# A change to a kernel

A Trainium2 kernel in raw Bass. Each change is traced through the code before it is run; then its result is given, and at the end why.

## The inputs

From the reference program:

~~~python
kernel_name = 'mk_decoder_postln_d1_seqx_r8_6d6fa4'
~~~

The reference program's inputs, by name, type and shape:

~~~text
x: float32 [32, 128, 128]
ctx_1024: float32 [32, 128, 128]
L0_attn_qkv_w: float32 [384, 128]
L0_attn_qkv_b: float32 [384]
L0_attn_out_w: float32 [128, 128]
L0_attn_out_b: float32 [128]
L0_xattn_W_proj: float32 [128, 128]
L0_xattn_b_proj: float32 [128]
L0_ffn_wg: float32 [128, 8]
L0_ffn_W1: float32 [8, 128, 512]
L0_ffn_b1: float32 [8, 512]
L0_ffn_W2: float32 [8, 512, 128]
L0_ffn_b2: float32 [8, 128]
~~~

## The kernel

This version passes the check below. Parts that the changes do not touch are left out, as marked.

~~~python
from contextlib import ExitStack
import concourse.bass as bass
from concourse import mybir
F32 = mybir.dt.float32
F32R = mybir.dt.float32r
BF16 = mybir.dt.bfloat16
U32 = mybir.dt.uint32
ALU = mybir.AluOpType
ACT = mybir.ActivationFunctionType
AX_X = mybir.AxisListType.X
P = 128
UNROLL = 4
FEATURE_EPS = 1e-6
DEN_EPS = 1e-6
LN_EPS = 1e-5
MASKED = -1e30
WINDOW = 64
HALVES = 4
ACT_JOBS = ([("s1", a, 1) for a in range(4)] + [("kx2", 0, 1), ("qx2", 0, 2)] + [("s2t", a, 3) for a in range(4)]
            + [("pv1", 0, 1), ("qx", 0, 0), ("kx", 0, 0), ("pv2", 0, 3), ("qm", 0, 2)])
DVE_JOBS = [("xT", 0, 0), ("qkv", 0, 0), ("x2T", 0, 4), ("lg", 0, 4), ("rk", 0, 4), ("y1", 0, 1),
            ("y1T", 0, 1), ("y2", 0, 3), ("o1", 0, 1), ("y2T", 0, 3), ("o2", 0, 3)]
class Step:
    def __init__(self, n, i=None, batches=32):
        self.n, self.i, self.batches = n, i, batches
    def has(self, lag):
        return 0 <= self.n - lag < self.batches
    def lin(self, value, per_step):
        return value if self.i is None else self.i * (per_step * UNROLL) + value
    def batch(self, lag):
        return self.lin(self.n - lag, 1)
    def slot(self, lag, ring):
        return (self.n - lag) % ring
    def upto(self, lag, per_batch=1, back=0, extra=0):
        if self.n - lag - back < 0:
            return None
        return self.lin((self.n - lag - back + 1) * per_batch + extra, per_batch)
    def landed(self, lag, per_batch, ring, back=0):
        if self.n - lag - back < 0:
            return None
        return self.lin(per_batch * ((self.n - lag - back) // ring + 1), per_batch // ring)
    def job(self, jobs, name, u, lag, back=0):
        at = [k for k, j in enumerate(jobs) if j[0] == name and j[1] == u][0]
        step = self.n - lag - back + jobs[at][2]
        if self.n - lag - back < 0:
            return None
        return self.lin(step * len(jobs) + at + 1, len(jobs))
class Seq:
    def __init__(self, eng, sem, per_step, behind):
        self.eng, self.sem, self.n, self.per_step, self.i, self.behind = eng, sem, 0, per_step, None, behind
    def mark(self, ins):
        self.n += 1
        ins.then_inc(self.sem, 1)
        return self.n
    def wait(self, alone=False):
        n = self.n if self.i is None else self.i * (self.per_step * UNROLL) + self.n
        wait(self.eng, self.sem, n, self.behind if alone else None)
def wait(eng, sem, value, behind=None):
    if sem is None or value is None or (isinstance(value, int) and value <= 0):
        return
    eng.wait_ge(sem, value)
    if behind is not None and not isinstance(value, int):
        eng.sem_inc(behind, 1)
def decoder(nc, x, ctx_in, qkv_w, qkv_b, out_w, out_b, proj_w, proj_b, wg, W1, b1, W2, b2, out):
    B, T, D = x.shape
    E, _, F = W1.shape
    HD = 8
    H = D // HD
    G = P // (HALVES * HD)
    NA = H // G
    VW = HALVES * HD
    SPREAD = 16 * G
    LOADED = 32
    N = B * T
    CAP = int(N / E * 1.25) + 1
    ET = -(-CAP // P)
    ER = -(-CAP // ET)
    CAPP = ER * ET
    TRASH = E * CAPP
    FC = F // P
    HALF = CAPP // 2
    LAST = 4
    LOOP = (2 * UNROLL, B)
    SCALE = float(HD) ** -0.5
    BIG = 1e6
    assert T == P and D == P and CAPP % 2 == 0 and B % UNROLL == 0
    buf = nc.dram_tensor("expert_in", [TRASH, D], F32, kind="Internal").ap()
    ybuf = nc.dram_tensor("expert_out", [TRASH + 1, D], F32, kind="Internal").ap()
    ctx = ExitStack()
    with ctx:
        def sb(name, shape, dt=F32):
            return ctx.enter_context(nc.sbuf_tensor(name, shape, dt))
        def ring(name, n, shape, dt=F32):
            return [sb(f"{name}{k}", shape, dt) for k in range(n)]
        def sem(name):
            return ctx.enter_context(nc.semaphore(name))
        act_bank = [ctx.enter_context(nc.psum_tensor(f"act_bank{k}", [P, 512], F32)) for k in range(4)]
        max_bank = [ctx.enter_context(nc.psum_tensor(f"max_bank{k}", [P, 512], F32)) for k in range(2)]
        dve_bank = [ctx.enter_context(nc.psum_tensor(f"dve_bank{k}", [P, 512], F32)) for k in range(2)]
        ident = sb("ident", [P, P])
# ... lines 101 to 109 left out
        woT = sb("woT", [P, D])
        wpT = sb("wpT", [P, D])
# ... lines 112 to 116 left out
        projb = sb("projb", [P, D])
        b2b = sb("b2b", [P, E, D])
        X = ring("X", 4, [P, D])
        C = ring("C", 4, [P, D])
        xb = ring("xb", 2, [P, D])
# ... lines 122 to 125 left out
        QX = ring("QX", 2, [P, H, HALVES, HD], F32R)
        KX = ring("KX", 2, [P, H, HALVES, HD], F32R)
        QT = ring("QT", 2, [P, NA, P], F32R)
        KT = ring("KT", 2, [P, NA, P], F32R)
        QE = ring("QE", 2, [P, G, NA, P], F32R)
        SC = NA * G * P
# ... lines 132 to 135 left out
        den1 = sb("den1", [P, H])
        rden1 = sb("rden1", [P, H])
        y1 = ring("y1", 2, [P, H, HD])
        y1T = ring("y1T", 2, [P, P])
        r1 = sb("r1", [P, D])
        st1 = sb("st1", [P, 6])
        mv1 = sb("mv1", [P, 2])
        ve1 = sb("ve1", [P, 1])
        rs1 = sb("rs1", [P, 1])
        x1 = ring("x1", 2, [P, D])
        x1b = ring("x1b", 4, [P, D])
        QX2 = ring("QX2", 2, [P, H, HALVES, HD], F32R)
        KX2 = ring("KX2", 2, [P, H, HALVES, HD], F32R)
# ... lines 149 to 154 left out
        QME = ring("QME", 2, [P, G, NA, P], F32R)
        yx2 = sb("yx2", [P, NA, P])
        rden2 = sb("rden2", [P, H])
        y2 = ring("y2", 2, [P, H, HD])
        y2T = ring("y2T", 2, [P, P])
        r2 = sb("r2", [P, D])
        st2 = sb("st2", [P, 6])
        mv2 = sb("mv2", [P, 2])
        ve2 = sb("ve2", [P, 1])
        rs2 = sb("rs2", [P, 1])
        x2 = ring("x2", 4, [P, D])
        x2T = ring("x2T", 2, [P, P])
        x2_all = sb("x2_all", [P, B, D])
        lg = ring("lg", 2, [P, E])
        lmax = sb("lmax", [P, 1])
        nlmax = ring("nlmax", 2, [P, 1])
        lexp = sb("lexp", [P, E])
        esum = ring("esum", 2, [P, 1])
# ... lines 173 to 190 left out
        EB = ring("EB", 2, [ER, ET, D])
        def late(at, rows, d0, d1):
            end = at + 2 * d0 * d1
            assert end <= 4 * SC
            return [arena[0:rows, at + k * d0 * d1:at + (k + 1) * d0 * d1].rearrange("p (a b) -> p a b", a=d0)
                    for k in range(2)], end
# ... lines 197 to 199 left out
        GR = 4
# ... lines 201 to 214 left out
        act_full = sem("act_full")
# ... lines 216 to 218 left out
        dve_full = sem("dve_full")
        dve_done = sem("dve_done")
        causal = sem("causal")
        xb_ready = sem("xb_ready")
        qkx_ready = sem("qkx_ready")
        kx2_ready = sem("kx2_ready")
        v2_ready = sem("v2_ready")
        spread_zero = sem("spread_zero")
        qe_in = [sem(f"qe_in{k}") for k in range(2)]
        ke_in = [sem(f"ke_in{k}") for k in range(2)]
        qme_in = [sem(f"qme_in{k}") for k in range(2)]
        qx2_ready = sem("qx2_ready")
        qm_ready = sem("qm_ready")
        var1_ready = sem("var1_ready")
        rstd1_ready = sem("rstd1_ready")
        x1_ready = sem("x1_ready")
        x1b_ready = sem("x1b_ready")
        var2_ready = sem("var2_ready")
        rstd2_ready = sem("rstd2_ready")
        x2_ready = sem("x2_ready")
        x2_kept = sem("x2_kept")
        logits_ready = sem("logits_ready")
        esum_ready = sem("esum_ready")
        oh_ready = sem("oh_ready")
        slot_ready = sem("slot_ready")
        scattered = [sem(f"scattered{k}") for k in range(4)]
# ... lines 245 to 255 left out
        passed = sem("passed")
# ... lines 257 to 263 left out
        CONSTS = 15
        COMB = 3 * GR
        NW = 14
        block = ctx.enter_context(nc.Block())
        def act_slot(s, name, u, lag):
            at = [k for k, j in enumerate(ACT_JOBS) if j[0] == name and j[1] == u][0]
            return act_bank[(s.n * len(ACT_JOBS) + at) % 4]
        def dve_slot(s, name):
            at = [k for k, j in enumerate(DVE_JOBS) if j[0] == name][0]
            return dve_bank[(s.n * len(DVE_JOBS) + at) % 2]
        def lag_of(jobs, name):
            return [j[2] for j in jobs if j[0] == name][0]
        def run(eng, step, loop_end=LOOP[1]):
            for n in range(LOOP[0]):
                step(Step(n))
            with eng.Fori(0, (loop_end - LOOP[0]) // UNROLL) as i:
                for k in range(UNROLL):
                    step(Step(LOOP[0] + k, i))
            for n in range(loop_end, B + LAST):
                step(Step(n))
        def run_own(eng, own, step):
            for n in range(LOOP[0]):
                step(Step(n))
            start = own.n
            with eng.Fori(0, (LOOP[1] - LOOP[0]) // UNROLL) as i:
                own.i = i
                for k in range(UNROLL):
                    step(Step(LOOP[0] + k, i))
            assert own.n - start == own.per_step * UNROLL, (own.n - start, own.per_step)
            own.i = None
            own.n = start + own.per_step * (LOOP[1] - LOOP[0])
            for n in range(LOOP[1], B + LAST):
                step(Step(n))
        @block.sync
        def _(sp):
            def load_batch(b, k):
                sp.dma_start(X[k][:], x[b]).then_inc(x_in[k], 16)
                sp.dma_start(C[k][:], ctx_in[b]).then_inc(x_in[k], 16)
# ... lines 302 to 324 left out
            def spread(s, copy, src, landing, rows):
                for j in range(G):
                    part = slice(VW * j, VW * j + rows)
                    sp.dma_start(copy[part, j].bitcast(F32), src[part].bitcast(F32)).then_inc(landing, 16)
            def step(s):
                if s.has(1):
                    k = s.slot(1, 2)
                    wait(sp, act_done, s.job(ACT_JOBS, "kx2", 0, 1), passed)
                    wait(sp, max_full, s.upto(1, NA, 2), passed)
                    spread(s, KE2[k], KT2[s.slot(1, 4)], ke_in[k], 3 * HD)
                if s.n >= 1 and (s.i is not None or s.n + 3 < B):
                    k = s.slot(-3, 4)
                    wait(sp, dve_full, s.job(DVE_JOBS, "xT", 0, 1), passed)
                    wait(sp, xb_ready, s.upto(1), passed)
                    wait(sp, kx2_ready, s.upto(1), passed)
                    wait(sp, v2_ready, s.upto(1), passed)
                    if s.i is None:
                        load_batch(s.n + 3, k)
                    else:
                        b = s.batch(-3)
                        sp.dma_start(X[k][:], x[bass.ds(b, 1)].rearrange("o t d -> (o t) d")).then_inc(x_in[k], 16)
                        sp.dma_start(C[k][:], ctx_in[bass.ds(b, 1)].rearrange("o t d -> (o t) d")).then_inc(x_in[k], 16)
                if s.has(0):
                    k = s.slot(0, 2)
                    wait(sp, act_done, s.job(ACT_JOBS, "qx", 0, 0), passed)
                    wait(sp, act_full, s.job(ACT_JOBS, "s1", NA - 1, 0, 2), passed)
                    spread(s, QE[k], QT[k], qe_in[k], VW)
                if s.has(2):
                    k = s.slot(2, 2)
                    wait(sp, act_done, s.job(ACT_JOBS, "qm", 0, 2), passed)
                    wait(sp, act_full, s.job(ACT_JOBS, "s2t", NA - 1, 2, 2), passed)
                    spread(s, QME[k], QM2[k], qme_in[k], VW)
            sp.wait_ge(spread_zero, 1)
            run(sp, step, B - UNROLL)
            def expert_rows(e, k, i):
                src = buf[e * CAPP:(e + 1) * CAPP, :] if i is None else buf[bass.ds(i * (2 * CAPP) + k * CAPP, CAPP), :]
                sp.dma_start(EB[k][:], src.rearrange("(c p) d -> p c d", p=ER)).then_inc(eb_in[k], 16)
            def expert_weights(e, k, i):
                w1 = W1[e] if i is None else W1[bass.ds(i * 2 + k, 1)].rearrange("o d f -> (o d) f")
                w2 = W2[e:e + 1] if i is None else W2[bass.ds(i * 2 + k, 1)]
                sp.dma_start(w1_sb[k][:], w1).then_inc(w_in[k], 16)
                sp.dma_start(w2_sb[k][:], w2.rearrange("o (c p) d -> p (o c) d", p=P)).then_inc(w_in[k], 16)
# ... lines 367 to 372 left out
            def store_y(k, i):
                wait(sp, y_done, i * (2 * ET) + (k + 1) * ET + 1, passed)
                dst = ybuf[bass.ds(i * (2 * CAPP) + k * CAPP, CAPP), :]
                sp.dma_start(dst.rearrange("(c p) d -> p c d", p=ER), yE[k][:]).then_inc(ye_out[k], 16)
# ... lines 377 to 399 left out
        def _(pool):
# ... lines 401 to 436 left out
            own = Seq(pool, pool_own, 2, passed)
            def heads(ap):
                return ap.rearrange("p (h d) -> p h d", d=HD)
            def twice(ap):
                return ap.unsqueeze(2).broadcast_to([P, H, 2, HD])
            def step(s):
                if s.has(1):
                    kx, c = KX2[s.slot(1, 2)], heads(C[s.slot(1, 4)][:])
                    wait(pool, act_full, s.job(ACT_JOBS, "kx2", 0, 1, 2), passed)
                    own.mark(g.tensor_copy(kx[:, :, 0:3:2, :], twice(c)))
                    own.wait()
                    g.tensor_tensor(kx[:, :, 1, :], c, kx[:, :, 0, :].bitcast(F32), ALU.subtract).then_inc(kx2_ready, 1)
                if s.has(1):
                    for a in range(NA):
                        wait(pool, act_done, s.job(ACT_JOBS, "s1", a, 1), passed)
                        sc = A1[s.slot(1, 2)][:, a]
                        g.affine_select(out=sc, in_=sc, compare_op=ALU.is_ge, fill=0.0, base=0,
                                        pattern=[[0, G], [1, P]], channel_multiplier=-1).then_inc(causal, 1)
                if s.has(0):
                    k = s.slot(0, 4)
                    wait(pool, x_in[k], s.landed(0, LOADED, 4), passed)
                    wait(pool, var1_ready, s.upto(0, 1, 2), passed)
                    g.tensor_tensor(xb[s.slot(0, 2)][:], X[k][:], outb[:], ALU.add).then_inc(xb_ready, 1)
                if s.has(2):
                    qx = QX2[s.slot(2, 2)][:, :, 3, :]
                    m = mx[s.slot(2, 2)][:].unsqueeze(2)
                    wait(pool, max_done, s.upto(2, NA), passed)
                    wait(pool, act_full, s.job(ACT_JOBS, "qx2", 0, 2), passed)
                    own.mark(g.tensor_copy(qx[:, :, 0:1], m))
                    own.wait()
                    g.tensor_tensor(qx[:, :, 1:2], m, qx[:, :, 0:1].bitcast(F32), ALU.subtract).then_inc(qm_ready, 1)
                if s.has(4):
                    k = s.slot(4, 4)
                    wait(pool, x2_ready, s.upto(4), passed)
                    wait(pool, slot_ready, s.upto(4), passed)
                    if s.n == 4:
                        pool.wait_ge(zeros_out, 16 * 5)
                    g.indirect_dma_start(out=buf, out_offset=bass.IndirectOffsetOnAxis(ap=sidx[k][:], axis=0),
                                         in_=x2[k][:], in_offset=None, bounds_check=TRASH - 1,
                                         oob_is_err=False).then_inc(scattered[k], 16)
                if s.has(1):
                    wait(pool, var1_ready, s.upto(1), passed)
                    g.tensor_tensor(rs1[:], ve1[:], minus_half[:, 0:1], ALU.pow).then_inc(rstd1_ready, 1)
                if s.has(1):
                    wait(pool, x1_ready, s.upto(1), passed)
                    wait(pool, var2_ready, s.upto(1, 1, 4), passed)
                    g.tensor_tensor(x1b[s.slot(1, 4)][:], x1[s.slot(1, 2)][:], projb[:], ALU.add).then_inc(x1b_ready, 1)
                if s.has(3):
                    wait(pool, var2_ready, s.upto(3), passed)
                    g.tensor_tensor(rs2[:], ve2[:], minus_half[:, 0:1], ALU.pow).then_inc(rstd2_ready, 1)
            run_own(pool, own, step)
            pool.wait_ge(zeros_out, 16 * 5)
            for k in range(2):
                pool.wait_ge(ye_out[k], 16 * (E // 2) + 16)
# ... lines 491 to 505 left out
        def _(pe):
# ... lines 507 to 513 left out
            def act_take(s, name, u=0):
                at = [k for k, j in enumerate(ACT_JOBS) if j[0] == name and j[1] == u][0]
                n = s.n * len(ACT_JOBS) + at
                if n >= 4:
                    wait(pe, act_done, s.lin(n - 3, len(ACT_JOBS)))
                return act_bank[n % 4]
            def dve_take(s, name):
                at = [k for k, j in enumerate(DVE_JOBS) if j[0] == name][0]
                n = s.n * len(DVE_JOBS) + at
                if n >= 2:
                    wait(pe, dve_done, s.lin(n - 1, len(DVE_JOBS)))
                return dve_bank[n % 2]
            def transposed(s, name, src, lag, ready, value):
                if not s.has(lag):
                    pe.drain().then_inc(act_full, 1)
                    return
                bank = act_take(s, name)
                wait(pe, ready, value)
                for a in range(NA):
                    mm = pe.transpose(bank[:, a * P:(a + 1) * P],
                                      src[:, a * G:(a + 1) * G].rearrange("p j c d -> p (j c d)").bitcast(F32), ident[:])
                mm.then_inc(act_full, 1)
            def small(s, name, lag):
                if not s.has(lag):
                    pe.drain().then_inc(dve_full, 1)
                    return None
                return dve_take(s, name)
            def weighted(s, name, lag, scores, V):
                if not s.has(lag):
                    pe.drain().then_inc(act_full, 1)
                    return
                bank = act_take(s, name)
                for a in range(NA):
                    if name == "pv1":
                        wait(pe, causal, s.upto(lag, NA, 0, a + 1 - NA))
                    else:
                        wait(pe, act_done, s.job(ACT_JOBS, "s2t", a, lag))
                    for j in range(G):
                        mm = pe.matmul(bank[VW * j:VW * (j + 1), a * P:(a + 1) * P], V[:, a * G + j, :],
                                       scores[:, a, j, :], start=True, stop=True, tile_position=(0, VW * j))
                mm.then_inc(act_full, 1)
            def turned(s, name, lag, src, product):
                bank = small(s, name, lag)
                if bank is None:
                    return
                wait(pe, act_done, s.job(ACT_JOBS, product, 0, lag))
                for a in range(NA):
                    mm = pe.transpose(bank[:, a * P:(a + 1) * P], src[:, a, :], ident[:])
                mm.then_inc(dve_full, 1)
            def step(s):
# ... lines 564 to 588 left out
                for a in range(NA):
# ... lines 590 to 594 left out
                    if a == 0:
                        wait(pe, act_done, s.job(ACT_JOBS, "kx2", 0, 3))
                        wait(pe, qme_in[s.slot(3, 2)], s.landed(3, SPREAD, 2))
                    pe.matmul(bank[:], KT2[s.slot(3, 4)][:, a, :], QME[s.slot(3, 2)][:, :, a, :],
                              start=False, stop=True).then_inc(act_full, 1)
                bank = small(s, "lg", 4)
                if bank is not None:
                    wait(pe, dve_done, s.job(DVE_JOBS, "x2T", 0, 4))
                    pe.matmul(bank[:, 0:E], x2T[s.slot(4, 2)][:], wg_sb[:], start=True, stop=True).then_inc(dve_full, 1)
                if s.has(2):
                    for a in range(NA):
# ... lines 606 to 616 left out
                if bank is not None:
                    wait(pe, oh_ready, s.upto(4))
                    pe.matmul(bank[:, 0:E], upto_t[:], oh[s.slot(4, 2)][:], start=True, stop=True)
                    pe.matmul(bank[:, E:2 * E], onesb[:], oh[s.slot(4, 2)][:], start=True, stop=True).then_inc(dve_full, 1)
                transposed(s, "qx", QX[s.slot(0, 2)], 0, qkx_ready, s.upto(0))
                transposed(s, "kx", KX[s.slot(0, 2)], 0, qkx_ready, s.upto(0))
                if s.has(3):
                    wait(pe, v2_ready, s.upto(3))
                weighted(s, "pv2", 3, P2[s.slot(3, 2)], V2[s.slot(3, 4)])
                turned(s, "y1", 1, yx1, "pv1")
                transposed(s, "qm", QX2[s.slot(2, 2)], 2, qm_ready, s.upto(2))
                bank = small(s, "y1T", 1)
                if bank is not None:
                    wait(pe, dve_done, s.job(DVE_JOBS, "y1", 0, 1))
                    pe.transpose(bank[:, 0:P], y1[s.slot(1, 2)][:].rearrange("p h d -> p (h d)"), ident[:]).then_inc(dve_full, 1)
                turned(s, "y2", 3, yx2, "pv2")
                bank = small(s, "o1", 1)
                if bank is not None:
                    wait(pe, dve_done, s.job(DVE_JOBS, "y1T", 0, 1))
                    pe.matmul(bank[:, 0:D], y1T[s.slot(1, 2)][:], woT[:], start=True, stop=True).then_inc(dve_full, 1)
                bank = small(s, "y2T", 3)
                if bank is not None:
                    wait(pe, dve_done, s.job(DVE_JOBS, "y2", 0, 3))
                    pe.transpose(bank[:, 0:P], y2[s.slot(3, 2)][:].rearrange("p h d -> p (h d)"), ident[:]).then_inc(dve_full, 1)
                bank = small(s, "o2", 3)
                if bank is not None:
                    wait(pe, dve_done, s.job(DVE_JOBS, "y2T", 0, 3))
                    pe.matmul(bank[:, 0:D], y2T[s.slot(3, 2)][:], wpT[:], start=True, stop=True).then_inc(dve_full, 1)
            run(pe, step)
            STEPS = B + LAST
            pe.wait_ge(act_done, STEPS * len(ACT_JOBS))
            pe.wait_ge(dve_done, STEPS * len(DVE_JOBS))
            pe.wait_ge(max_done, B * G)
            TB = [(0, 4), (4, ET)]
# ... lines 651 to 683 left out
        def _(act):
            def move(s, name, lag, dst, last_read, copied=(None, None)):
                if not s.has(lag):
                    act.drain().then_inc(act_done, 1)
                    return
                wait(act, act_full, s.job(ACT_JOBS, name, 0, lag))
                wait(act, *last_read)
                wait(act, *copied)
                nc.scalar.copy(dst[:].rearrange("p a t -> p (a t)"), act_slot(s, name, 0, lag)[:]).then_inc(act_done, 1)
            def step(s):
                for a in range(NA):
                    if not s.has(1):
                        act.drain().then_inc(act_done, 1)
                        continue
                    wait(act, act_full, s.job(ACT_JOBS, "s1", a, 1))
                    if a == 0:
                        wait(act, act_full, s.job(ACT_JOBS, "pv1", 0, 1, 2))
                    nc.scalar.copy(A1[s.slot(1, 2)][:, a].rearrange("p j t -> p (j t)"),
                                   act_slot(s, "s1", a, 1)[:]).then_inc(act_done, 1)
                k = s.slot(1, 2)
                move(s, "kx2", 1, KT2[s.slot(1, 4)], (act_full, s.job(ACT_JOBS, "s2t", NA - 1, 1, 4)),
                     (ke_in[k], s.landed(1, SPREAD, 2, 4)))
                move(s, "qx2", 2, QT2[s.slot(2, 2)], (max_full, s.upto(2, NA, 2)))
                if s.has(4):
                    k = s.slot(4, 2)
                    wait(act, logits_ready, s.upto(4))
                    wait(act, slot_ready, s.upto(4, 1, 2))
                    nc.scalar.activation(lexp[:], lg[k][:], ACT.Exp, bias=nlmax[k][:],
                                         accum_out=esum[k][:]).then_inc(esum_ready, 1)
                for a in range(NA):
                    if not s.has(3):
                        act.drain().then_inc(act_done, 1)
                        continue
                    wait(act, act_full, s.job(ACT_JOBS, "s2t", a, 3))
                    if a == 0:
                        wait(act, act_full, s.job(ACT_JOBS, "pv2", 0, 3, 2))
                    nc.scalar.activation(P2[s.slot(3, 2)][:, a].rearrange("p j t -> p (j t)"),
                                         act_slot(s, "s2t", a, 3)[:], ACT.Exp, scale=SCALE).then_inc(act_done, 1)
                if s.has(4):
                    wait(act, x2_ready, s.upto(4), passed)
                    nc.scalar.copy(x2_all[:, bass.ds(s.batch(4), 1), :].rearrange("p o d -> p (o d)"),
                                   x2[s.slot(4, 4)][:]).then_inc(x2_kept, 1)
                if s.has(1):
                    wait(act, x_in[s.slot(1, 4)], s.landed(1, LOADED, 4))
                    wait(act, act_full, s.job(ACT_JOBS, "pv2", 0, 1, 4))
                    nc.scalar.copy(V2[s.slot(1, 4)][:, :, 0:HD],
                                   C[s.slot(1, 4)][:].rearrange("p (h d) -> p h d", d=HD)).then_inc(v2_ready, 1)
                move(s, "pv1", 1, yx1, (dve_full, s.job(DVE_JOBS, "y1", 0, 1, 1)))
                k = s.slot(0, 2)
                move(s, "qx", 0, QT[k], (qe_in[k], s.landed(0, SPREAD, 2, 2)))
                move(s, "kx", 0, KT[k], (act_full, s.job(ACT_JOBS, "s1", NA - 1, 0, 2)))
                move(s, "pv2", 3, yx2, (dve_full, s.job(DVE_JOBS, "y2", 0, 3, 1)))
                k = s.slot(2, 2)
                move(s, "qm", 2, QM2[k], (qme_in[k], s.landed(2, SPREAD, 2, 2)))
# ... lines 738 to 750 left out
        def _(dve):
# ... lines 752 to 765 left out
            def twice(ap):
                return ap.rearrange("p (h d) -> p h d", d=HD).unsqueeze(2).broadcast_to([P, H, 2, HD])
            def moved(s, name, lag, dst):
                if not s.has(lag):
                    dve.drain().then_inc(dve_done, 1)
                    return
                wait(dve, dve_full, s.job(DVE_JOBS, name, 0, lag))
                v.tensor_copy(dst[:], dve_slot(s, name)[:, 0:P]).then_inc(dve_done, 1)
            def normed(s, name, lag, y, rden, guard, last_read):
                if not s.has(lag):
                    dve.drain().then_inc(dve_done, 1)
                    return
                wait(dve, dve_full, s.job(DVE_JOBS, name, 0, lag))
                wait(dve, dve_full, last_read)
                yd = dve_slot(s, name)[:].rearrange("p (h d) -> p h d", d=VW)
                if guard is not None:
                    own.mark(v.tensor_scalar(den1[:], yd[:, :, HD], guard, None, ALU.max))
                    own.wait()
                    own.mark(v.reciprocal(rden[:], den1[:]))
                else:
                    own.mark(v.reciprocal(rden[:], yd[:, :, HD]))
                own.wait()
                v.tensor_tensor(y[:], yd[:, :, 0:HD], rden[:].unsqueeze(2).broadcast_to([P, H, HD]),
                                ALU.mult).then_inc(dve_done, 1)
            def residual(s, name, lag, r, st, mv, ve, base, ready):
                if not s.has(lag):
                    dve.drain().then_inc(dve_done, 1)
                    return
                wait(dve, dve_full, s.job(DVE_JOBS, name, 0, lag))
                wait(dve, *ready)
                v.tensor_tensor(r[:], dve_slot(s, name)[:, 0:D], base[:], ALU.add).then_inc(dve_done, 1)
                wait(dve, dve_done, s.job(DVE_JOBS, name, 0, lag))
                own.mark(v.bn_stats(st[:], r[:]))
                own.wait(alone=True)
                own.mark(v.bn_aggr(mv[:], st[:]))
                own.wait()
            def step(s):
                moved(s, "xT", 0, xT[s.slot(0, 2)])
                if s.has(0):
                    bank = dve_slot(s, "qkv")
                    wait(dve, dve_full, s.job(DVE_JOBS, "qkv", 0, 0))
                    own.mark(v.tensor_tensor(qkz[:], bank[:, 0:2 * D], qkvb[:, 0:2 * D], ALU.add))
                    wait(dve, act_full, s.job(ACT_JOBS, "pv1", 0, 0, 2))
                    v.tensor_tensor(V1[s.slot(0, 2)][:, :, 0:HD],
                                    bank[:, 2 * D:3 * D].rearrange("p (h d) -> p h d", d=HD),
# ... lines 811 to 818 left out
                    for stack, high, low, z in ((QX, slice(0, 2), slice(2, 4), qk[:, 0:D]),
                                                (KX, slice(0, 4, 2), slice(1, 4, 2), qk[:, D:2 * D])):
                        last = v.tensor_tensor(stack[s.slot(0, 2)][:, :, low, :], twice(z),
                                               stack[s.slot(0, 2)][:, :, high, :].bitcast(F32), ALU.subtract)
                    last.then_inc(qkx_ready, 1)
                else:
                    dve.drain().then_inc(dve_done, 1)
                moved(s, "x2T", 4, x2T[s.slot(4, 2)])
                if s.has(4):
                    k = s.slot(4, 2)
                    wait(dve, dve_full, s.job(DVE_JOBS, "lg", 0, 4))
                    wait(dve, esum_ready, s.upto(4, 1, 2))
                    v.tensor_copy(lg[k][:], dve_slot(s, "lg")[:, 0:E]).then_inc(dve_done, 1)
                    wait(dve, dve_done, s.job(DVE_JOBS, "lg", 0, 4))
                    own.mark(v.tensor_reduce(lmax[:], lg[k][:], AX_X, ALU.max))
# ... lines 834 to 851 left out
                if s.has(4):
# ... lines 853 to 871 left out
                    if s.upto(4, 1, 4) is not None:
                        q = (s.n - 4) // 4
                        wait(dve, scattered[s.slot(4, 4)], 16 * q if s.i is None else s.i * 16 + 16 * q)
                    v.tensor_scalar(gidx_all[:, bass.ds(b, 1)], slot2[:], float(TRASH), None, ALU.min)
                    v.tensor_copy(sidx[s.slot(4, 4)][:], slot2[:]).then_inc(slot_ready, 1)
                else:
                    dve.drain().then_inc(dve_done, 1)
                normed(s, "y1", 1, y1[s.slot(1, 2)], rden1, DEN_EPS, s.job(DVE_JOBS, "y1T", 0, 1, 2))
                moved(s, "y1T", 1, y1T[s.slot(1, 2)])
                normed(s, "y2", 3, y2[s.slot(3, 2)], rden2, None, s.job(DVE_JOBS, "y2T", 0, 3, 2))
                residual(s, "o1", 1, r1, st1, mv1, ve1, xb[s.slot(1, 2)], (xb_ready, s.upto(1)))
                if s.has(1):
                    v.tensor_scalar(ve1[:], mv1[:, 1:2], LN_EPS, None, ALU.add).then_inc(var1_ready, 1)
                moved(s, "y2T", 3, y2T[s.slot(3, 2)])
                residual(s, "o2", 3, r2, st2, mv2, ve2, x1b[s.slot(3, 4)], (x1b_ready, s.upto(3)))
                if s.has(3):
                    v.tensor_scalar(ve2[:], mv2[:, 1:2], LN_EPS, None, ALU.add).then_inc(var2_ready, 1)
                if s.has(1):
                    wait(dve, rstd1_ready, s.upto(1))
                    wait(dve, x1b_ready, s.upto(1, 1, 2))
                    v.tensor_scalar(x1[s.slot(1, 2)][:], r1[:], mv1[:, 0:1], rs1[:], ALU.subtract,
                                    ALU.mult).then_inc(x1_ready, 1)
                    wait(dve, x1_ready, s.upto(1))
                    wait(dve, act_full, s.job(ACT_JOBS, "qm", 0, 1, 2))
                    xx, qx = x1[s.slot(1, 2)][:].rearrange("p (h d) -> p h d", d=HD), QX2[s.slot(1, 2)]
                    own.mark(v.tensor_copy(qx[:, :, 0:2, :], xx.unsqueeze(2).broadcast_to([P, H, 2, HD])))
                    own.wait()
                    v.tensor_tensor(qx[:, :, 2, :], xx, qx[:, :, 0, :].bitcast(F32), ALU.subtract).then_inc(qx2_ready, 1)
                if s.has(3):
                    wait(dve, rstd2_ready, s.upto(3))
                    wait(dve, dve_full, s.job(DVE_JOBS, "x2T", 0, 3, 4))
                    wait(dve, x2_kept, s.upto(3, 1, 4))
                    if s.upto(3, 1, 4) is not None:
                        q = (s.n - 3) // 4
                        wait(dve, scattered[s.slot(3, 4)], 16 * q if s.i is None else s.i * 16 + 16 * q)
                    v.tensor_scalar(x2[s.slot(3, 4)][:], r2[:], mv2[:, 0:1], rs2[:], ALU.subtract,
                                    ALU.mult).then_inc(x2_ready, 1)
            run_own(dve, own, step)
            with dve.Fori(0, E // 2) as i:
                for k in range(2):
# ... lines 912 to 947 left out
_INS = ['x', 'ctx_1024', 'L0_attn_qkv_w', 'L0_attn_qkv_b', 'L0_attn_out_w', 'L0_attn_out_b',
        'L0_xattn_W_proj', 'L0_xattn_b_proj', 'L0_ffn_wg', 'L0_ffn_W1', 'L0_ffn_b1', 'L0_ffn_W2', 'L0_ffn_b2']
def kernel(**inputs):
# ... lines 951 to 956 left out
    for name in _INS:
        a = _np.ascontiguousarray(inputs[name])
        arrays[f"in_{name}"] = a
        args.append(nc.dram_tensor(f"in_{name}", a.shape, _mybir.dt.from_np(a.dtype), kind="ExternalInput").ap())
    shape = tuple(inputs['x'].shape)
    args.append(nc.dram_tensor("out_x", shape, _mybir.dt.from_np(_np.dtype('float32')), kind="ExternalOutput").ap())
# ... lines 963 to 966 left out
~~~

## The check

Each version is built for the chip and then run in the instruction-level simulator with its race detector on. The run must end, and the outputs must be finite and agree with the reference within bounds. A version can fail by a data race, a semaphore race, a deadlock, NaN or inf, wrong values, a read of memory that it has not written, or a refusal by the build. The simulator fills memory that was never written with NaN and refuses most reads of bytes that still belong to an earlier tile.

## Change 1, to the kernel above

~~~diff
--- before.py
+++ after.py
@@ -17,9 +17,9 @@
 WINDOW = 64
 HALVES = 4
 ACT_JOBS = ([("s1", a, 1) for a in range(4)] + [("kx2", 0, 1), ("qx2", 0, 2)] + [("s2t", a, 3) for a in range(4)]
-            + [("pv1", 0, 1), ("qx", 0, 0), ("kx", 0, 0), ("pv2", 0, 3), ("qm", 0, 2)])
+            + [("qx", 0, 0), ("kx", 0, 0), ("pv1", 0, 1), ("pv2", 0, 3), ("qm", 0, 2)])
 DVE_JOBS = [("xT", 0, 0), ("qkv", 0, 0), ("x2T", 0, 4), ("lg", 0, 4), ("rk", 0, 4), ("y1", 0, 1),
-            ("y1T", 0, 1), ("y2", 0, 3), ("o1", 0, 1), ("y2T", 0, 3), ("o2", 0, 3)]
+            ("y2", 0, 3), ("y1T", 0, 1), ("y2T", 0, 3), ("o1", 0, 1), ("o2", 0, 3)]
 class Step:
     def __init__(self, n, i=None, batches=32):
         self.n, self.i, self.batches = n, i, batches
@@ -52,8 +52,9 @@
         self.n += 1
         ins.then_inc(self.sem, 1)
         return self.n
-    def wait(self, alone=False):
-        n = self.n if self.i is None else self.i * (self.per_step * UNROLL) + self.n
+    def wait(self, mark=None, alone=False):
+        n = self.n if mark is None else mark
+        n = n if self.i is None else self.i * (self.per_step * UNROLL) + n
         wait(self.eng, self.sem, n, self.behind if alone else None)
 def wait(eng, sem, value, behind=None):
     if sem is None or value is None or (isinstance(value, int) and value <= 0):
@@ -440,12 +441,10 @@
             def twice(ap):
                 return ap.unsqueeze(2).broadcast_to([P, H, 2, HD])
             def step(s):
-                if s.has(1):
-                    kx, c = KX2[s.slot(1, 2)], heads(C[s.slot(1, 4)][:])
-                    wait(pool, act_full, s.job(ACT_JOBS, "kx2", 0, 1, 2), passed)
-                    own.mark(g.tensor_copy(kx[:, :, 0:3:2, :], twice(c)))
-                    own.wait()
-                    g.tensor_tensor(kx[:, :, 1, :], c, kx[:, :, 0, :].bitcast(F32), ALU.subtract).then_inc(kx2_ready, 1)
+                if s.has(2):
+                    wait(pool, x1_ready, s.upto(2), passed)
+                    wait(pool, var2_ready, s.upto(2, 1, 4), passed)
+                    g.tensor_tensor(x1b[s.slot(2, 4)][:], x1[s.slot(2, 2)][:], projb[:], ALU.add).then_inc(x1b_ready, 1)
                 if s.has(1):
                     for a in range(NA):
                         wait(pool, act_done, s.job(ACT_JOBS, "s1", a, 1), passed)
@@ -457,6 +456,12 @@
                     wait(pool, x_in[k], s.landed(0, LOADED, 4), passed)
                     wait(pool, var1_ready, s.upto(0, 1, 2), passed)
                     g.tensor_tensor(xb[s.slot(0, 2)][:], X[k][:], outb[:], ALU.add).then_inc(xb_ready, 1)
+                if s.has(0):
+                    kx, c = KX2[s.slot(0, 2)], heads(C[s.slot(0, 4)][:])
+                    wait(pool, act_full, s.job(ACT_JOBS, "kx2", 0, 0, 2), passed)
+                    own.mark(g.tensor_copy(kx[:, :, 0:3:2, :], twice(c)))
+                    own.wait()
+                    g.tensor_tensor(kx[:, :, 1, :], c, kx[:, :, 0, :].bitcast(F32), ALU.subtract).then_inc(kx2_ready, 1)
                 if s.has(2):
                     qx = QX2[s.slot(2, 2)][:, :, 3, :]
                     m = mx[s.slot(2, 2)][:].unsqueeze(2)
@@ -477,10 +482,6 @@
                 if s.has(1):
                     wait(pool, var1_ready, s.upto(1), passed)
                     g.tensor_tensor(rs1[:], ve1[:], minus_half[:, 0:1], ALU.pow).then_inc(rstd1_ready, 1)
-                if s.has(1):
-                    wait(pool, x1_ready, s.upto(1), passed)
-                    wait(pool, var2_ready, s.upto(1, 1, 4), passed)
-                    g.tensor_tensor(x1b[s.slot(1, 4)][:], x1[s.slot(1, 2)][:], projb[:], ALU.add).then_inc(x1b_ready, 1)
                 if s.has(3):
                     wait(pool, var2_ready, s.upto(3), passed)
                     g.tensor_tensor(rs2[:], ve2[:], minus_half[:, 0:1], ALU.pow).then_inc(rstd2_ready, 1)
@@ -597,6 +598,8 @@
                         wait(pe, qme_in[s.slot(3, 2)], s.landed(3, SPREAD, 2))
                     pe.matmul(bank[:], KT2[s.slot(3, 4)][:, a, :], QME[s.slot(3, 2)][:, :, a, :],
                               start=False, stop=True).then_inc(act_full, 1)
+                transposed(s, "qx", QX[s.slot(0, 2)], 0, qkx_ready, s.upto(0))
+                transposed(s, "kx", KX[s.slot(0, 2)], 0, qkx_ready, s.upto(0))
                 bank = small(s, "lg", 4)
                 if bank is not None:
                     wait(pe, dve_done, s.job(DVE_JOBS, "x2T", 0, 4))
@@ -618,30 +621,23 @@
                     wait(pe, oh_ready, s.upto(4))
                     pe.matmul(bank[:, 0:E], upto_t[:], oh[s.slot(4, 2)][:], start=True, stop=True)
                     pe.matmul(bank[:, E:2 * E], onesb[:], oh[s.slot(4, 2)][:], start=True, stop=True).then_inc(dve_full, 1)
-                transposed(s, "qx", QX[s.slot(0, 2)], 0, qkx_ready, s.upto(0))
-                transposed(s, "kx", KX[s.slot(0, 2)], 0, qkx_ready, s.upto(0))
                 if s.has(3):
                     wait(pe, v2_ready, s.upto(3))
                 weighted(s, "pv2", 3, P2[s.slot(3, 2)], V2[s.slot(3, 4)])
                 turned(s, "y1", 1, yx1, "pv1")
+                turned(s, "y2", 3, yx2, "pv2")
                 transposed(s, "qm", QX2[s.slot(2, 2)], 2, qm_ready, s.upto(2))
-                bank = small(s, "y1T", 1)
-                if bank is not None:
-                    wait(pe, dve_done, s.job(DVE_JOBS, "y1", 0, 1))
-                    pe.transpose(bank[:, 0:P], y1[s.slot(1, 2)][:].rearrange("p h d -> p (h d)"), ident[:]).then_inc(dve_full, 1)
-                turned(s, "y2", 3, yx2, "pv2")
-                bank = small(s, "o1", 1)
-                if bank is not None:
-                    wait(pe, dve_done, s.job(DVE_JOBS, "y1T", 0, 1))
-                    pe.matmul(bank[:, 0:D], y1T[s.slot(1, 2)][:], woT[:], start=True, stop=True).then_inc(dve_full, 1)
-                bank = small(s, "y2T", 3)
-                if bank is not None:
-                    wait(pe, dve_done, s.job(DVE_JOBS, "y2", 0, 3))
-                    pe.transpose(bank[:, 0:P], y2[s.slot(3, 2)][:].rearrange("p h d -> p (h d)"), ident[:]).then_inc(dve_full, 1)
-                bank = small(s, "o2", 3)
-                if bank is not None:
-                    wait(pe, dve_done, s.job(DVE_JOBS, "y2T", 0, 3))
-                    pe.matmul(bank[:, 0:D], y2T[s.slot(3, 2)][:], wpT[:], start=True, stop=True).then_inc(dve_full, 1)
+                for name, lag, product, y in (("y1T", 1, "y1", y1), ("y2T", 3, "y2", y2)):
+                    bank = small(s, name, lag)
+                    if bank is not None:
+                        wait(pe, dve_done, s.job(DVE_JOBS, product, 0, lag))
+                        pe.transpose(bank[:, 0:P], y[s.slot(lag, 2)][:].rearrange("p h d -> p (h d)"),
+                                     ident[:]).then_inc(dve_full, 1)
+                for name, lag, product, yT, w in (("o1", 1, "y1T", y1T, woT), ("o2", 3, "y2T", y2T, wpT)):
+                    bank = small(s, name, lag)
+                    if bank is not None:
+                        wait(pe, dve_done, s.job(DVE_JOBS, product, 0, lag))
+                        pe.matmul(bank[:, 0:D], yT[s.slot(lag, 2)][:], w[:], start=True, stop=True).then_inc(dve_full, 1)
             run(pe, step)
             STEPS = B + LAST
             pe.wait_ge(act_done, STEPS * len(ACT_JOBS))
@@ -704,12 +700,6 @@
                 move(s, "kx2", 1, KT2[s.slot(1, 4)], (act_full, s.job(ACT_JOBS, "s2t", NA - 1, 1, 4)),
                      (ke_in[k], s.landed(1, SPREAD, 2, 4)))
                 move(s, "qx2", 2, QT2[s.slot(2, 2)], (max_full, s.upto(2, NA, 2)))
-                if s.has(4):
-                    k = s.slot(4, 2)
-                    wait(act, logits_ready, s.upto(4))
-                    wait(act, slot_ready, s.upto(4, 1, 2))
-                    nc.scalar.activation(lexp[:], lg[k][:], ACT.Exp, bias=nlmax[k][:],
-                                         accum_out=esum[k][:]).then_inc(esum_ready, 1)
                 for a in range(NA):
                     if not s.has(3):
                         act.drain().then_inc(act_done, 1)
@@ -719,6 +709,15 @@
                         wait(act, act_full, s.job(ACT_JOBS, "pv2", 0, 3, 2))
                     nc.scalar.activation(P2[s.slot(3, 2)][:, a].rearrange("p j t -> p (j t)"),
                                          act_slot(s, "s2t", a, 3)[:], ACT.Exp, scale=SCALE).then_inc(act_done, 1)
+                k = s.slot(0, 2)
+                move(s, "qx", 0, QT[k], (qe_in[k], s.landed(0, SPREAD, 2, 2)))
+                move(s, "kx", 0, KT[k], (act_full, s.job(ACT_JOBS, "s1", NA - 1, 0, 2)))
+                if s.has(4):
+                    k = s.slot(4, 2)
+                    wait(act, logits_ready, s.upto(4))
+                    wait(act, slot_ready, s.upto(4, 1, 2))
+                    nc.scalar.activation(lexp[:], lg[k][:], ACT.Exp, bias=nlmax[k][:],
+                                         accum_out=esum[k][:]).then_inc(esum_ready, 1)
                 if s.has(4):
                     wait(act, x2_ready, s.upto(4), passed)
                     nc.scalar.copy(x2_all[:, bass.ds(s.batch(4), 1), :].rearrange("p o d -> p (o d)"),
@@ -729,9 +728,6 @@
                     nc.scalar.copy(V2[s.slot(1, 4)][:, :, 0:HD],
                                    C[s.slot(1, 4)][:].rearrange("p (h d) -> p h d", d=HD)).then_inc(v2_ready, 1)
                 move(s, "pv1", 1, yx1, (dve_full, s.job(DVE_JOBS, "y1", 0, 1, 1)))
-                k = s.slot(0, 2)
-                move(s, "qx", 0, QT[k], (qe_in[k], s.landed(0, SPREAD, 2, 2)))
-                move(s, "kx", 0, KT[k], (act_full, s.job(ACT_JOBS, "s1", NA - 1, 0, 2)))
                 move(s, "pv2", 3, yx2, (dve_full, s.job(DVE_JOBS, "y2", 0, 3, 1)))
                 k = s.slot(2, 2)
                 move(s, "qm", 2, QM2[k], (qme_in[k], s.landed(2, SPREAD, 2, 2)))
@@ -771,36 +767,61 @@
                     return
                 wait(dve, dve_full, s.job(DVE_JOBS, name, 0, lag))
                 v.tensor_copy(dst[:], dve_slot(s, name)[:, 0:P]).then_inc(dve_done, 1)
-            def normed(s, name, lag, y, rden, guard, last_read):
-                if not s.has(lag):
-                    dve.drain().then_inc(dve_done, 1)
-                    return
-                wait(dve, dve_full, s.job(DVE_JOBS, name, 0, lag))
-                wait(dve, dve_full, last_read)
-                yd = dve_slot(s, name)[:].rearrange("p (h d) -> p h d", d=VW)
-                if guard is not None:
-                    own.mark(v.tensor_scalar(den1[:], yd[:, :, HD], guard, None, ALU.max))
-                    own.wait()
-                    own.mark(v.reciprocal(rden[:], den1[:]))
-                else:
-                    own.mark(v.reciprocal(rden[:], yd[:, :, HD]))
-                own.wait()
-                v.tensor_tensor(y[:], yd[:, :, 0:HD], rden[:].unsqueeze(2).broadcast_to([P, H, HD]),
-                                ALU.mult).then_inc(dve_done, 1)
-            def residual(s, name, lag, r, st, mv, ve, base, ready):
-                if not s.has(lag):
-                    dve.drain().then_inc(dve_done, 1)
-                    return
-                wait(dve, dve_full, s.job(DVE_JOBS, name, 0, lag))
-                wait(dve, *ready)
-                v.tensor_tensor(r[:], dve_slot(s, name)[:, 0:D], base[:], ALU.add).then_inc(dve_done, 1)
-                wait(dve, dve_done, s.job(DVE_JOBS, name, 0, lag))
-                own.mark(v.bn_stats(st[:], r[:]))
-                own.wait(alone=True)
-                own.mark(v.bn_aggr(mv[:], st[:]))
-                own.wait()
+            def normed(s):
+                stages = {}
+                for name, lag, last_read in (("y1", 1, "y1T"), ("y2", 3, "y2T")):
+                    if s.has(lag):
+                        wait(dve, dve_full, s.job(DVE_JOBS, name, 0, lag))
+                        wait(dve, dve_full, s.job(DVE_JOBS, last_read, 0, lag, 2))
+                        yd = stages[name] = dve_slot(s, name)[:].rearrange("p (h d) -> p h d", d=VW)
+                        if name == "y1":
+                            guarded = own.mark(v.tensor_scalar(den1[:], yd[:, :, HD], DEN_EPS, None, ALU.max))
+                        else:
+                            inverse2 = own.mark(v.reciprocal(rden2[:], yd[:, :, HD]))
+                if "y1" in stages:
+                    own.wait(guarded)
+                    inverse1 = own.mark(v.reciprocal(rden1[:], den1[:]))
+                for name, y, rden in (("y1", y1[s.slot(1, 2)], rden1), ("y2", y2[s.slot(3, 2)], rden2)):
+                    if name not in stages:
+                        dve.drain().then_inc(dve_done, 1)
+                        continue
+                    own.wait(inverse1 if name == "y1" else inverse2)
+                    v.tensor_tensor(y[:], stages[name][:, :, 0:HD], rden[:].unsqueeze(2).broadcast_to([P, H, HD]),
+                                    ALU.mult).then_inc(dve_done, 1)
+            def residuals(s):
+                parts = [("o1", 1, r1, st1, mv1, ve1, xb[s.slot(1, 2)], xb_ready, var1_ready),
+                         ("o2", 3, r2, st2, mv2, ve2, x1b[s.slot(3, 4)], x1b_ready, var2_ready)]
+                for name, lag, r, _, _, _, base, ready, _ in parts:
+                    if not s.has(lag):
+                        dve.drain().then_inc(dve_done, 1)
+                        continue
+                    wait(dve, dve_full, s.job(DVE_JOBS, name, 0, lag))
+                    wait(dve, ready, s.upto(lag))
+                    v.tensor_tensor(r[:], dve_slot(s, name)[:, 0:D], base[:], ALU.add).then_inc(dve_done, 1)
+                parts = [part for part in parts if s.has(part[1])]
+                marks = []
+                for name, lag, r, st, *_ in parts:
+                    wait(dve, dve_done, s.job(DVE_JOBS, name, 0, lag))
+                    marks.append(own.mark(v.bn_stats(st[:], r[:])))
+                for k, (_, _, _, st, mv, *_) in enumerate(parts):
+                    own.wait(marks[k], alone=True)
+                    marks[k] = own.mark(v.bn_aggr(mv[:], st[:]))
+                for k, (_, _, _, _, mv, ve, _, _, ready) in enumerate(parts):
+                    own.wait(marks[k])
+                    v.tensor_scalar(ve[:], mv[:, 1:2], LN_EPS, None, ALU.add).then_inc(ready, 1)
             def step(s):
                 moved(s, "xT", 0, xT[s.slot(0, 2)])
+                if s.has(2):
+                    wait(dve, rstd1_ready, s.upto(2))
+                    wait(dve, x1b_ready, s.upto(2, 1, 2))
+                    v.tensor_scalar(x1[s.slot(2, 2)][:], r1[:], mv1[:, 0:1], rs1[:], ALU.subtract,
+                                    ALU.mult).then_inc(x1_ready, 1)
+                    wait(dve, x1_ready, s.upto(2))
+                    wait(dve, act_full, s.job(ACT_JOBS, "qm", 0, 2, 2))
+                    xx, qx = x1[s.slot(2, 2)][:].rearrange("p (h d) -> p h d", d=HD), QX2[s.slot(2, 2)]
+                    own.mark(v.tensor_copy(qx[:, :, 0:2, :], xx.unsqueeze(2).broadcast_to([P, H, 2, HD])))
+                    own.wait()
+                    v.tensor_tensor(qx[:, :, 2, :], xx, qx[:, :, 0, :].bitcast(F32), ALU.subtract).then_inc(qx2_ready, 1)
                 if s.has(0):
                     bank = dve_slot(s, "qkv")
                     wait(dve, dve_full, s.job(DVE_JOBS, "qkv", 0, 0))
@@ -823,6 +844,15 @@
                     last.then_inc(qkx_ready, 1)
                 else:
                     dve.drain().then_inc(dve_done, 1)
+                if s.has(4):
+                    wait(dve, rstd2_ready, s.upto(4))
+                    wait(dve, dve_full, s.job(DVE_JOBS, "x2T", 0, 4, 4))
+                    wait(dve, x2_kept, s.upto(4, 1, 4))
+                    if s.upto(4, 1, 4) is not None:
+                        q = (s.n - 4) // 4
+                        wait(dve, scattered[s.slot(4, 4)], 16 * q if s.i is None else s.i * 16 + 16 * q)
+                    v.tensor_scalar(x2[s.slot(4, 4)][:], r2[:], mv2[:, 0:1], rs2[:], ALU.subtract,
+                                    ALU.mult).then_inc(x2_ready, 1)
                 moved(s, "x2T", 4, x2T[s.slot(4, 2)])
                 if s.has(4):
                     k = s.slot(4, 2)
@@ -876,36 +906,10 @@
                     v.tensor_copy(sidx[s.slot(4, 4)][:], slot2[:]).then_inc(slot_ready, 1)
                 else:
                     dve.drain().then_inc(dve_done, 1)
-                normed(s, "y1", 1, y1[s.slot(1, 2)], rden1, DEN_EPS, s.job(DVE_JOBS, "y1T", 0, 1, 2))
+                normed(s)
                 moved(s, "y1T", 1, y1T[s.slot(1, 2)])
-                normed(s, "y2", 3, y2[s.slot(3, 2)], rden2, None, s.job(DVE_JOBS, "y2T", 0, 3, 2))
-                residual(s, "o1", 1, r1, st1, mv1, ve1, xb[s.slot(1, 2)], (xb_ready, s.upto(1)))
-                if s.has(1):
-                    v.tensor_scalar(ve1[:], mv1[:, 1:2], LN_EPS, None, ALU.add).then_inc(var1_ready, 1)
                 moved(s, "y2T", 3, y2T[s.slot(3, 2)])
-                residual(s, "o2", 3, r2, st2, mv2, ve2, x1b[s.slot(3, 4)], (x1b_ready, s.upto(3)))
-                if s.has(3):
-                    v.tensor_scalar(ve2[:], mv2[:, 1:2], LN_EPS, None, ALU.add).then_inc(var2_ready, 1)
-                if s.has(1):
-                    wait(dve, rstd1_ready, s.upto(1))
-                    wait(dve, x1b_ready, s.upto(1, 1, 2))
-                    v.tensor_scalar(x1[s.slot(1, 2)][:], r1[:], mv1[:, 0:1], rs1[:], ALU.subtract,
-                                    ALU.mult).then_inc(x1_ready, 1)
-                    wait(dve, x1_ready, s.upto(1))
-                    wait(dve, act_full, s.job(ACT_JOBS, "qm", 0, 1, 2))
-                    xx, qx = x1[s.slot(1, 2)][:].rearrange("p (h d) -> p h d", d=HD), QX2[s.slot(1, 2)]
-                    own.mark(v.tensor_copy(qx[:, :, 0:2, :], xx.unsqueeze(2).broadcast_to([P, H, 2, HD])))
-                    own.wait()
-                    v.tensor_tensor(qx[:, :, 2, :], xx, qx[:, :, 0, :].bitcast(F32), ALU.subtract).then_inc(qx2_ready, 1)
-                if s.has(3):
-                    wait(dve, rstd2_ready, s.upto(3))
-                    wait(dve, dve_full, s.job(DVE_JOBS, "x2T", 0, 3, 4))
-                    wait(dve, x2_kept, s.upto(3, 1, 4))
-                    if s.upto(3, 1, 4) is not None:
-                        q = (s.n - 3) // 4
-                        wait(dve, scattered[s.slot(3, 4)], 16 * q if s.i is None else s.i * 16 + 16 * q)
-                    v.tensor_scalar(x2[s.slot(3, 4)][:], r2[:], mv2[:, 0:1], rs2[:], ALU.subtract,
-                                    ALU.mult).then_inc(x2_ready, 1)
+                residuals(s)
             run_own(dve, own, step)
             with dve.Fori(0, E // 2) as i:
                 for k in range(2):
~~~

### Trace

1. The diff, hunk by hunk.
   - `ACT_JOBS`: `qx`, `kx` go ahead of `pv1`. `DVE_JOBS`: the tail becomes y1, y2, y1T, y2T, o1, o2.
   - `Seq.wait`: new first parameter `mark`.
   - Pool: `KX2` goes from lag 1 to lag 0, after `xb`. `x1b` goes from lag 1 to lag 2, at the head of the step.
   - PE: `qx`/`kx` transposes come right after s2t; the tail is regrouped.
   - ACT: `qx`/`kx` moves come after s2t; the `Exp` of the logits follows them.
   - DVE: `normed` and `residuals` interleave two batches; `x1`/`QX2` goes to lag 2 after xT; `x2` goes to lag 4 before x2T.

2. Do the issue orders agree with the ACT list? The list reads s1 0-3, kx2 4, qx2 5, s2t 6-9, qx 10, kx 11, pv1 12, pv2 13, qm 14. ACT code order: s1, kx2, qx2, s2t, qx, kx, pv1, pv2, qm. PE: s2t, qx, kx, then lg, the lag-2 block, rk, pv2, y1, y2, qm. The pv1 issue is left out (partly left out: kernel, PE step). Old order put pv1 after s2t and before qx, so it sits in the gap between the lag-2 loop and rk, which the new qx/kx precede. The orders match. Bank of qx is job n%4; `act_take` waits `n - 3`, so job 6 (s2t 0) has left the bank before qx writes it.

3. DVE list: xT 0, qkv 1, x2T 2, lg 3, rk 4, y1 5, y2 6, y1T 7, y2T 8, o1 9, o2 10. PE tail emits y1, y2, then y1T, y2T, then o1, o2. DVE: `normed` increments for y1 then y2, then two `moved`, then `residuals` o1, o2. At step 1, lag 3 is absent: y1 multiplies, then y2 drains; at step 33 y1 drains first. Increment order always follows the list.

4. Can two banks hold y1 and y2 together? `dve_take` for job 6 waits until jobs 0-4 are done, with y1 in the other bank. y1T (7) takes y1's bank after `wait(pe, dve_done, n-1)`, which covers job 5. y2T (8) covers job 6; o1 covers y1T; the next xT (11) covers o1. DVE waits both `dve_full` values before finishing either, and PE needs no y1 completion to issue y2. No cycle, and no bank is written while DVE reads it.

5. Marks. Steady DVE marks before: 2+1 for y, 2+2 for residuals, 1 for QX2. After: `guarded`, `inverse2`, `inverse1`, two `bn_stats`, two `bn_aggr`, one QX2. Equal, so `own.per_step` holds. Pool keeps 2 per step; over the first 8 steps KX2 now marks 8 times rather than 7, but `start = own.n` is absolute. With m the count before `normed`: guarded m+1, inverse2 m+2, inverse1 m+3. `own.wait(inverse1)` and `own.wait(inverse2)` name the needed values. The Trainium skill states the VectorE queue is strict FIFO, so a later increment does not stand in for an earlier one. The explicit wait matters, since the skill says the pipeline flush does not make a same-engine read-after-write safe; each chain (den1, rden, st, mv, r) has one.

6. Tuple unpacking in `residuals`: nine fields; indices 3 st, 4 mv, 5 ve, 6 base, 7 input semaphore, 8 output semaphore. All three patterns pick these. `r1` is waited on by `dve_done` of o1 before `bn_stats`.

7. Are single buffers r1, mv1, ve1, rs1 overwritten early? At step n, x1 of batch n-2 waits `rstd1_ready` n-1 and reads r1, mv1, rs1, then awaits its own `x1_ready`; only later does `residuals` write r1 for batch n-1. Pool writes rs1 for n-1 after that `var1_ready`. For the second set, x2 of batch n-4 is issued before o2 of batch n-3 writes r2; its completion is covered when PE's lg/rk chain and slot work follow x2T, whose `dve_done` the step goes on to use. rs2 is rewritten only after `var2_ready` for n-3. ve1 and ve2 are guarded by the rstd waits.

8. x1 at lag 2: `QX2` slot wait is qm lag 2 back 2, at step n-2, batch n-4, the previous user. x1 ring 2: `x1b_ready` for n-4. x1b ring 4: `var2_ready` for n-6. o2 at step n reads x1b of batch n-3, made at Pool step n-1. At n=2 batch 0 is first, from r1 of step 1.

9. x2 at lag 4: at n=8, batch 4, slot 0, q=1, wait `i*16 + 16`: one earlier scatter. At n=35, batch 31, q=7: seven earlier scatters on slot 3. Readers x2T, `x2_all` and scatter are all lag 4 and wait on `x2_ready` where printed (the x2T line is left out: partly left out: kernel, PE step); the slot's old readers are covered by x2T back 4, `x2_kept` back 4 and `scattered`.

10. KX2 at lag 0: reads `C[s.slot(0, 4)]`; the preceding `xb` block waits `x_in[k]` for 32 per round, both X and C. At n=0 that is 32. The old first KX2 write at step 1 also followed only step 0's xb wait, so no preamble order is lost. Ring-2 guard: kx2 back 2 at step n-1, batch n-2. SP reloads C of batch n-1 after `kx2_ready` n, satisfied earlier than before.

11. Is there a cycle? DVE x1 at step n needs xT of step n and Pool's rs1 of step n-1. PE's qx2 then has its input before DVE reaches qkv, whichever side of qkv PE places it. DVE x2 needs qkv, which the list puts before x2T on PE. PE qx needs `qkx_ready`, issued before x2T on DVE. ACT s2t no longer waits behind `logits_ready`; `Exp` waits lg, which PE issues after qx/kx, needing only s2t 0 and 1 moved. Pool's head needs `x1_ready` of step n, which needs nothing from Pool step n, so causal and pv1 follow. SP's load waits `v2_ready`, behind `x2_ready` on ACT, and nothing before step n+3 needs the data it loads, though the `QE` and `QME` spreads of step n stand behind it on SP.

12. Step 7 rested r2 on a loose chain. A firmer line: o2's add waits `dve_full` of o2, whose PE chain passes x2T of the same step, itself dependent on x2. The riskiest access is thus x2's read of r2 ahead of the o2 add, and that dependency closes it. No fault appears in printed lines; the forecast is a pass, with the left-out post-loop waits as remaining doubt.

Verdict before the run: it passes the check (chance of passing: 86 in 100).

### Result

The version passed the check.

## Why change 1 passed

A near version deadlocked:

~~~text
DeadlockException: Deadlock detected!
simulate(): machine quiescent with 17 timeline(s) still parked — deadlock:
  core 0 I-163: parked on SemWait { wait: SyncWait { sync_type: semaphore, id: 119, ant_name: Some("v2_ready"), wait_mode: sem_ge_imm, wait_value: Some(4), wait_reg: None }, receive_overhead_ns: 0 }
  core 0 I-1831: parked on SemWait { wait: SyncWait { sync_type: semaphore, id: 110, ant_name: Some("act_done"), wait_mode: sem_ge_imm, wait_value: Some(67), wait_reg: None }, receive_overhead_ns: 12 }
[cut]
~~~

From that version to this one:

~~~diff
--- before.py
+++ after.py
@@ -701,10 +701,4 @@
                      (ke_in[k], s.landed(1, SPREAD, 2, 4)))
                 move(s, "qx2", 2, QT2[s.slot(2, 2)], (max_full, s.upto(2, NA, 2)))
-                if s.has(4):
-                    k = s.slot(4, 2)
-                    wait(act, logits_ready, s.upto(4))
-                    wait(act, slot_ready, s.upto(4, 1, 2))
-                    nc.scalar.activation(lexp[:], lg[k][:], ACT.Exp, bias=nlmax[k][:],
-                                         accum_out=esum[k][:]).then_inc(esum_ready, 1)
                 for a in range(NA):
                     if not s.has(3):
@@ -719,4 +713,10 @@
                 move(s, "qx", 0, QT[k], (qe_in[k], s.landed(0, SPREAD, 2, 2)))
                 move(s, "kx", 0, KT[k], (act_full, s.job(ACT_JOBS, "s1", NA - 1, 0, 2)))
+                if s.has(4):
+                    k = s.slot(4, 2)
+                    wait(act, logits_ready, s.upto(4))
+                    wait(act, slot_ready, s.upto(4, 1, 2))
+                    nc.scalar.activation(lexp[:], lg[k][:], ACT.Exp, bias=nlmax[k][:],
+                                         accum_out=esum[k][:]).then_inc(esum_ready, 1)
                 if s.has(4):
                     wait(act, x2_ready, s.upto(4), passed)
~~~

The riskiest place is the new order of ACT and PE inside one step. PE now issues the `qx` and `kx` transposes before `lg`. The code decides it: `act_take` makes job n wait for `act_done` n - 3. At step 4 `qx` is job 4*15 + 10 = 70, so PE waits for 67, the completion of job 66, the `s2t` move with a = 0.

In the near version ACT held the logits `Exp` ahead of the `s2t` moves. At step 4, its first trip, it does `wait(act, logits_ready, s.upto(4))`, value 1. The logits come from `lg`, behind `qx` on PE. ACT waited for PE and PE for ACT.

The message fits: I-1831 parked on `act_done` 67, very likely that `qx` wait; the same value at `pv2` lies later on PE. I-163 on `v2_ready` 4 is likely SP's load at step 4, a follower, since the fourth `V2` copy stands behind `Exp` on ACT.

This version puts `Exp` after the `qx` and `kx` moves, so 67 and 68 are reached first and PE goes on to `lg`. In the original kernel `lg` preceded `qx` on PE, so `Exp` before `s2t` was harmless there.

On a chip. No chip run of this version is shown, and a pass in the simulator leaves that open.

The trace in hindsight. The forecast was right. Step 11 decided it: "ACT s2t no longer waits behind `logits_ready`", with `qx` and `kx` needing s2t 0 and 1; recounted, those are `act_done` 67 and 68 at step 4.

Step 5 holds: with in-order marks on one semaphore, value m+1 is reached by `guarded` and not by a later mark, and value m+3 implies the first three marks are done; the counts of the marks it lists (8 before and after) are right. Step 6 miscounts: `residuals` unpacks the nine fields in four patterns, not three, though all four pick the right fields.

Step 12 names `r2` as the riskiest access, while the near run shows the ACT and PE order was the nearer one. Steps 2, 9 and 12 lean on left-out PE lines (`pv1`, `x2T`). The pass settles those orders for the simulator only.

To carry over. When a change moves jobs on one engine's queue past a job that another engine waits for, recompute the bank-reuse wait of each moved job and check that the awaited completion does not sit, on its own queue, behind a wait for the job just overtaken.
